# A change to a kernel

A Trainium2 kernel in raw Bass. Each change is traced through the code before it is run; then its result is given, and at the end why.

## The inputs

From the reference program:

~~~python
kernel_name = 'mk_cond_resid_d4_seqx_r8_7f607d'
~~~

The reference program's inputs, by name, type and shape:

~~~text
x: float32 [128, 32, 128]
itok_B_0_2: int32 [128]
itok_Sx32_0_1023: int32 [32, 32]
condB_uprev: float32 [128]
itok_B_0_7: int32 [128]
itok_B_0_15: int32 [128]
mask_SxS_bk0: bool [32, 32]
mask_Sx32_bk1: bool [32, 32]
L0_cond_W1: float32 [128, 32]
L0_cond_b1: float32 [32]
L0_cond_v: float32 [32]
L1_cond_Wq: float32 [128, 128]
L1_cond_bq: float32 [128]
L1_cond_Wk: float32 [128, 128]
L1_cond_bk: float32 [128]
L1_cond_Wv: float32 [128, 128]
L1_cond_bv: float32 [128]
L1_cond_Wo: float32 [128, 128]
L1_cond_bo: float32 [128]
L2_cond_wi: float32 [512, 128]
L2_cond_wo: float32 [128, 512]
L2_cond_common_wi_a: float32 [16, 128]
L2_cond_common_wi_b: float32 [512, 16]
L2_cond_common_wo_a: float32 [16, 512]
L2_cond_common_wo_b: float32 [128, 16]
L2_cond_experts_wi_a: float32 [8, 16, 128]
L2_cond_experts_wi_b: float32 [8, 512, 16]
L2_cond_experts_wo_a: float32 [8, 16, 512]
L2_cond_experts_wo_b: float32 [8, 128, 16]
L3_cond_fc1_w: float32 [512, 128]
L3_cond_fc1_b: float32 [512]
L3_cond_fc2_w: float32 [96, 512]
L3_cond_fc2_b: float32 [96]
L3_cond_experts_w: float32 [16, 32, 512]
L3_cond_experts_b: float32 [16, 32]
~~~

## The kernel

This version passes the check below. Parts that the changes do not touch are left out, as marked.

~~~python
from contextlib import ExitStack
import concourse.bass as bass
from concourse import mybir
F32 = mybir.dt.float32
F32R = mybir.dt.float32r
I32 = mybir.dt.int32
U8 = mybir.dt.uint8
ALU = mybir.AluOpType
ACT = mybir.ActivationFunctionType
AX = mybir.AxisListType
P = 128
B = 128
S = 32
D = 128
Q4 = P // S
G = 4
TOK = G * P
NBLK = B * S // TOK
ROWS = G * Q4
TILES = B // Q4
A0 = 32
TH = 3
H = 16
DH = D // H
HG = 4
H4 = H // HG
F = 512
FC = F // P
RANK = 16
E2 = 8
E3 = 16
# ... lines 32 to 35 left out
LAM_MAX, LAM_RATE, ALPHA = 10.0, 5.0, 2.0
I_TYPE, I_E2, I_E3, I_IDX, I_END = 0, 32, 160, 288, 320
C_SIGN, C_IOTA, C_U, C_HEAD, C_BQ, C_BK, C_FC1B, C_E2, C_E3, C_BO, C_BV, C_B1, C_V, C_IDENT, C_END = (
    0, 32, 64, 96, 100, 104, 108, 112, 113, 114, 115, 116, 117, 117 + P, 117 + 2 * P)
A_W1, A_Q, A_K, A_V, A_O, A_END = 0, 96, 96 + D, 96 + 2 * D, 96 + 3 * D, 96 + 4 * D
R_IA, R_IB, R_OA, R_OB, R_FB, R_END = 0, D, D + F, D + 2 * F, 2 * D + 2 * F, 3 * D + 2 * F
W_EIA, W_EIB, W_EOB, W_FC1, W_EOA, W_I, W_O, W_END = (
    0, P, P + F, 2 * P + F, 2 * P + 2 * F, 2 * P + 3 * F, 2 * P + 4 * F, 2 * P + 5 * F)
N_EIA, N_EIB, N_FC1, N_I, N_END = 0, P, P + F, P + 2 * F, P + 3 * F
EARLY = W_END + R_END + I_END
DMA_ROWS = [r for r in range(ROWS) if r % Q4 != Q4 - 1]
def cond_resid_kernel(nc, xt, xn, ints, bools, cols, attn_w, rank_w, ffn_w, fc2t, e3t, out):
    with ExitStack() as ctx:
        def sb(name, shape, dt=F32):
            return ctx.enter_context(nc.sbuf_tensor(name, shape, dt))
        def bank(name):
            return ctx.enter_context(nc.psum_tensor(name, [P, 512], F32))
        def sem(name):
            return ctx.enter_context(nc.semaphore(name))
        ints_s = sb("ints_s", [P, I_END], I32)
        bools_s = sb("bools_s", [P, 2 * S // 4], I32)
        cols_s = sb("cols_s", [P, C_END])
        attn_s = sb("attn_s", [D, A_END])
# ... lines 59 to 62 left out
        ffn_s = early[:, 0:W_END]
        rank_s = early[0:E3 + 1, W_END:W_END + R_END]
        intf = early[:, W_END + R_END:W_END + R_END + I_END]
        aT, bpair = (early[:, a:b] for a, b in ((EARLY, EARLY + F), (EARLY + F, EARLY + F + 2 * D)))
        bpair = bpair.rearrange("p (k d) -> p k d", k=2)
        ident = cols_s[:, C_IDENT:C_IDENT + P]
        scorer_s = sb("scorer_s", [P, 2])
        vblk = sb("vblk", [P, P])
# ... lines 71 to 73 left out
        ffn_p = parts("ffn", [P, N_END])
        emask = sb("emask", [P, 2])
        weff = sb("weff", [P, E2, FC, D])
        e2i = sb("e2i", [P, B], I32)
# ... lines 78 to 80 left out
        idxm = sb("idxm", [P, S])
        mk = sb("mk", [P, 2 * S])
# ... lines 83 to 86 left out
        lam = sb("lam", [P, TILES])
        sparse = sb("sparse", [P, TILES])
        dense = sb("dense", [P, TILES])
        bias = sb("bias", [P, TILES, S])
        hits = bias
        oh2 = sb("oh2", [P, B])
        oh3 = sb("oh3", [E3 + 1, B])
        e3i = sb("e3i", [P, B], I32)
# ... lines 95 to 100 stand in the diff
        l0e = sb("l0e", [P, G, S])
        l0m, l0d, l0r = sb("l0m", [P, G]), sb("l0d", [P, G]), sb("l0r", [P, G])
        l0c = sb("l0c", [P, G])
        poolP = sb("poolP", [P, G, P])
        x1T = sb("x1T", [D, TOK])
        bqk = sb("bqk", [P, 2])
# ... lines 107 to 117 left out
        x2p = parts("x2", [D, TOK])
# ... lines 119 to 125 left out
        hT = sb("hT", [P, FC, TOK])
        hid = hT
        btmp = hT[:, 0:2, :].rearrange("p c (r s) -> p (c r) s", s=S)
        rw = sb("rw", [P, ROWS, FC, D])
        o_s = sb("o_s", [P, G, D])
        pA0, pA1, pS0, pS1, pV, pB0, pB1, pB2 = (
# ... lines 132 to 143 stand in the diff
        q_ps, k_ps, v_ps = sem("q_ps"), sem("k_ps"), sem("v_ps")
        bqk_sb, q_sb, k_sb, v_sb = sem("bqk_sb"), sem("q_sb"), sem("k_sb"), sem("v_sb")
        sc_begun, sc_ps, sc_sb, mx_sb = sem("sc_begun"), sem("sc_ps"), sem("sc_sb"), sem("mx_sb")
        sub_sb, ex_sb, pt_sb, pv_ps = sem("sub_sb"), sem("ex_sb"), sem("pt_sb"), sem("pv_ps")
        rc_sb, on_sb, o_sb = sem("rc_sb"), sem("on_sb"), sem("o_sb")
        wo_ps, x2_sb, x2h_sb, x2l_sb = sem("wo_ps"), sem("x2_sb"), sem("x2h_sb"), sem("x2l_sb")
        low_ps, low_sb, lowl_sb = sem("low_ps"), sem("low_sb"), sem("lowl_sb")
        hid_ps, hid_sb, rwo_sb = sem("hid_ps"), sem("hid_sb"), [sem("rwo_sb%d" % g) for g in range(G)]
        aT_ps, aT_sb, bpair_sb, weff_ps, weff_sb = (
            sem("aT_ps"), sem("aT_sb"), sem("bpair_sb"), sem("weff_ps"), sem("weff_sb"))
        out_ps, outn_sb, outT_ps = sem("out_ps"), sem("outn_sb"), sem("outT_ps")
        x3_sb, x3b_sb, rwp_sb = sem("x3_sb"), sem("x3b_sb"), sem("rwp_sb")
        x3l_sb, x3t_ps, x3n_sb = sem("x3l_sb"), sem("x3t_ps"), sem("x3n_sb")
        g_ps, g_sb = sem("g_ps"), sem("g_sb")
        rw_sb, fin_ps, res_sb = sem("rw_sb"), sem("fin_ps"), sem("res_sb")
        def at(eng, s, value):
# ... lines 160 to 166 stand in the diff
            def by_token(x):
                return x[:, :].unsqueeze(1).to_broadcast([P, n, S])
            def by_tile(x):
                return x[:, first:last].unsqueeze(2).to_broadcast([P, n, S])
            b, t = bias[:, first:last, :], btmp[:, first:last, :]
            return ((b, by_token(ltab), by_tile(sparse), ALU.mult),
                    (t, by_token(ntab), by_tile(dense), ALU.mult), (b, b, t, ALU.add))
# ... lines 174 to 184 stand in the diff
            def load_xN(i):
                at(sp, pool_ps, i)
                sp.dma_start(xN[:, :, :], xn[i]).then_inc(ld_xN, 16)
            def load_x(i):
                load_xT(i)
                load_xN(i)
            def store(i):
                at(sp, res_sb, i + 1)
# ... lines 193 to 204 stand in the diff
                             fc2t[:, c, :].unsqueeze(1).to_broadcast([P, ROWS, SHARED])).then_inc(ld_rw, 16)
            load_x(2)
            def gather(i):
                for r in DMA_ROWS:
                    if r % Q4 == 0:
                        at(sp, out_ps, G * (i - 1) + r // Q4 + 1)
# ... lines 211 to 217 stand in the diff
            with sp.Fori(3, NBLK) as n:
                load_x(n)
                gather(n - 2)
# ... lines 221 to 223 left out
            gather(NBLK - 1)
            store(NBLK - 2)
            store(NBLK - 1)
# ... lines 227 to 244 stand in the diff
                                   rmax[:, g % 2, :].unsqueeze(2).to_broadcast([P, H, S]),
                                   ALU.subtract).then_inc(sub_sb, 1)
            def biased_x3(i):
                at(pool, x3_sb, 2 * i + 1)
                at(pool, x3t_ps, i)
                pool.tensor_tensor(x3b[:, :].rearrange("p (r s) -> p r s", s=S),
                                   x3T[:, :].rearrange("p (r s) -> p r s", s=S),
                                   fbias[:, bass.ds(ROWS * i, ROWS)].unsqueeze(2).to_broadcast([P, ROWS, S]),
                                   ALU.add).then_inc(x3b_sb, 1)
# ... lines 254 to 261 left out
            def out_weights(i):
                for g in range(G):
                    at(pool, out_ps, G * (i - 1) + g + 1)
                    row = Q4 * g + Q4 - 1
                    e = pool.value_load(e2i[0:1, bass.ds(ROWS * i + row, 1)], min_val=0, max_val=E2 - 1)
                    pool.tensor_copy(rwo[:, row, :, :].rearrange("p c d -> p (c d)"),
                                     weff[:, bass.ds(e, 1), :, :].rearrange("p o c d -> p (o c d)")).then_inc(rwp_sb, 1)
            def weight_lows(to, first, width, n):
# ... lines 270 to 290 stand in the diff
            subtract_max(0, 0)
# ... lines 292 to 298 stand in the diff
            pool.tensor_tensor(*of_dense).then_inc(bias_sb, 1)
            pool.wait_ge(bias_sb, 2)
            pool.tensor_tensor(*both).then_inc(bias_sb, 1)
            def step_of(n):
                at(pool, x3b_sb, n - 1)
                if isinstance(n, int) and n == 1:
                    pool.wait_ge(weff_sb, E2)
# ... lines 306 to 308 left out
                if isinstance(n, int) and n == 1:
                    pool.wait_ge(ld_rw, 16 * N_RW)
# ... lines 311 to 322 left out
            out_weights(NBLK - 1)
            for part in range(G):
                expert_weights(NBLK - 1, part)
# ... lines 326 to 332 stand in the diff
                act.activation(th[:, :], pV[:, 0:P], ACT.Tanh, bias=scorer_s[:, 0:1]).then_inc(th_sb, 1)
            def l0_exps(i):
                at(act, l0_step, L0_STEPS * i + 3)
                act.activation(l0e[:, :, :], l0s[:, :, :], ACT.Exp).then_inc(l0_exp, 1)
            def queries(i):
                at(act, q_ps, i + 1)
                at(act, sc_ps, HG * i)
                act.activation(qT[:, :], pA1[:, :], ACT.Identity, bias=bqk[:, 0:1]).then_inc(q_sb, 1)
            def values(i):
                at(act, v_ps, i + 1)
                for q in range(Q4):
                    part = slice(S * q, S * q + S)
                    act.activation(vb[part, :, :, q, 0:DH].rearrange("p g h d -> p (g h) d"),
                                   pV[part, :].rearrange("p (n d) -> p n d", d=DH), ACT.Copy).then_inc(v_sb, 1)
            def exps(i, g):
                t = G * i + g
                at(act, sub_sb, t + 1)
                at(act, pt_sb, t - 1)
                act.activation(ex[:, g % 2, :, :], sc[:, g % 2, :, :], ACT.Exp).then_inc(ex_sb, 1)
            def relu(i, c):
                at(act, hid_ps, FC * i + c + 1)
                act.activation(hid[:, c, :], [pB1, pB2, pB0, pB1][c][:, :], ACT.Relu).then_inc(hid_sb, 1)
            def gelu(i, c):
                at(act, g_ps, FC * i + c + 1)
                act.activation(hT[:, c, :], GIN[c][:, :], ACT.Gelu,
                               bias=cols_s[:, C_FC1B + c:C_FC1B + c + 1]).then_inc(g_sb, 1)
            def out_rows(i):
                at(act, out_ps, G * (i + 1))
                act.activation(outn[:, :, :].rearrange("p g d -> p (g d)"), pB2[:, :], ACT.Copy).then_inc(outn_sb, 1)
# ... lines 362 to 372 stand in the diff
                act.activation(x2p[0][:, :], x2T[:, :], ACT.Copy).then_inc(x2h_sb, 1)
            def table(n, function):
                at(act, tables, 2 * n - (2 if function is ACT.Exp else 1))
                act.activation(spare[:, :], cols_s[:, C_IOTA:C_IOTA + 1], function).then_inc(tables, 1)
            def weight_highs(to, first, width):
                act.activation(ffn_p[0][:, to:to + width], ffn_s[:, first:first + width], ACT.Copy).then_inc(w_high, 1)
# ... lines 379 to 413 stand in the diff
                if next_block:
                    tanh(n + 1)
                if last is not None:
# ... lines 417 to 445 left out
        def _(pe):
            mm = pe.matmul
            def keep_busy(n, ps, w):
                for _ in range(n):
                    mm(ps[:, :], w[:, 0:P], w[:, 0:TOK], start=True, stop=True)
# ... lines 451 to 457 left out
            def scorer_out(i):
                at(pe, th_sb, i + 1)
                at(pe, q_sb, i)
                mm(pA1[:, 0:P], vblk[:, :], th[:, :], start=True, stop=True).then_inc(s_ps, 1)
            def pooling(i):
                at(pe, ld_xN, 16 * (i + 1))
                at(pe, l0_step, L0_STEPS * (i + 1))
                at(pe, k_sb, i)
                for g in range(G):
                    last = mm(pA0[:, P * g:P * g + P], xN[:, g, :], poolP[:, g, :], start=True, stop=True)
                last.then_inc(pool_ps, 1)
            def project(i, ps, w, done):
                at(pe, x1_sb, i + 1)
                mm(ps[:, :], w[:, :], x1T[:, :], start=True, stop=True).then_inc(done, 1)
            def queries(i):
                project(i, pA1, wq_s, q_ps)
# ... lines 474 to 480 stand in the diff
            def by_head(ps):
                return ps[:, :].rearrange("p (h g t) -> p h g t", h=H4, g=G)
            def scores(i, pair):
                if pair == 0:
                    at(pe, q_sb, i + 1)
                    at(pe, k_sb, i + 1)
                    at(pe, g_sb, FC * (i - 1))
                at(pe, sc_sb, HG * i + 2 * pair)
                pe.sem_inc(sc_begun, 1)
                last = [None, None]
                for g in range(G):
                    for q in range(Q4):
                        row = slice(P * g + S * q, P * g + S * q + S)
                        for u in range(2):
                            k = slice(S * (2 * pair + u), S * (2 * pair + u) + S)
                            last[u] = mm(by_head(pS[u])[S * q:S * q + S, :, g, :], qT[k, row], kb[k, :, row],
                                         start=True, stop=True)
                last[0].then_inc(sc_ps, 1)
                last[1].then_inc(sc_ps, 1)
            def weigh(i, hg):
                at(pe, pt_sb, HG * i + hg + 1)
                if hg == 0:
                    at(pe, v_sb, Q4 * (i + 1))
                if hg == 2:
                    at(pe, on_sb, HG * i + 2)
                w = Q4 * (DH + 1)
                for g in range(G):
                    for h4 in range(H4):
                        at_col = (hg % 2) * G * w + g * w
                        last = mm(pV[S * h4:S * h4 + S, at_col:at_col + w], pt[:, hg % 2, G * h4 + g, :],
                                  vb[:, g, H4 * hg + h4, :, :], start=True, stop=True)
                last.then_inc(pv_ps, 1)
            def attn_out(i):
                at(pe, o_sb, i + 1)
                mm(pV[:, :], wo_s[:, :], oT[:, :, :], start=True, stop=True).then_inc(wo_ps, 1)
# ... lines 516 to 528 left out
            def low(i):
                at(pe, x2h_sb, i + 1)
                at(pe, x3_sb, 2 * i - 1)
                parts3(pB0[:, :], weight(N_EIA), whole(x2p), True, True, (x2l_sb, i + 1)).then_inc(low_ps, 1)
# ... lines 533 to 543 left out
            def out_rows(i):
                at(pe, hid_sb, FC * (i + 1))
                for g in range(G):
                    at(pe, rwo_sb[g], 16 * len(DMA_ROWS) // G * (i + 1))
                    at(pe, rwp_sb, G * i + g + 1)
                    for c in range(FC):
                        for q in range(Q4):
                            tok = slice(P * g + S * q, P * g + S * q + S)
                            last = mm(pB2[S * q:S * q + S, P * g:P * g + P], hid[:, c, tok],
                                      rwo[:, Q4 * g + q, c, :], start=(c == 0), stop=(c == FC - 1))
                    last.then_inc(out_ps, 1)
            def out_turn(i):
                at(pe, outn_sb, i + 1)
                for g in range(G):
                    last = pe.transpose(pB0[:, P * g:P * g + P], outn[:, g, :], ident[:, :])
# ... lines 559 to 585 stand in the diff
                    if c == 2:
                        at(pe, sc_sb, G * NBLK if isinstance(i, int) and i == NBLK - 1 else G * (i + 2))
                    high, low_part = weight(N_FC1, c)
                    mm(GIN[c][:, :], high, x3p[0][:, :], start=True, stop=False)
                    mm(GIN[c][:, :], low_part, x3p[0][:, :], start=False, stop=False)
                at(pe, x3l_sb, i + 1)
                for c in range(FC - 1):
                    mm(GIN[c][:, :], weight(N_FC1, c)[0], x3p[1][:, :], start=False, stop=True).then_inc(g_ps, 1)
                parts3(GIN[FC - 1][:, :], weight(N_FC1, FC - 1), whole(x3p), True, True).then_inc(g_ps, 1)
# ... lines 595 to 613 left out
            def prepare_wi():
                mm(pB0[:, :], factor(R_IA, D), factor(R_IB, F), start=True, stop=True).then_inc(prep_pe, 1)
            def prepare_wo():
                for c in range(FC):
                    last = mm(pB1[:, P * c:P * c + P], factor(R_OA + P * c, P), factor(R_OB, D), start=True, stop=True)
# ... lines 619 to 672 stand in the diff
                if last is not None:
                    token_major(last)
                if next_block:
                    scorer_in(n + 1)
                if last is not None:
# ... lines 678 to 683 stand in the diff
                    scorer_out(n + 1)
                if last is not None:
                    final(last, 2)
                scores(n, 0)
                if last is not None:
# ... lines 689 to 702 left out
                weigh(n, 2)
                out_rows(n - 1)
                weigh(n, 3)
                if next_block:
# ... lines 707 to 712 stand in the diff
                step_of(n, n - 2)
            step_of(NBLK - 1, NBLK - 3, False)
# ... lines 715 to 731 left out
        def _(dve):
            tt, ts, stt = dve.tensor_tensor, dve.tensor_scalar, dve.scalar_tensor_tensor
            def step(ins):
# ... lines 735 to 750 stand in the diff
                n = last - first
                step(tt(masked[:, first:last, :], cols_s[:, C_SIGN:C_SIGN + S].unsqueeze(1).to_broadcast([P, n, S]),
                        neg_c[:, first:last].unsqueeze(2).to_broadcast([P, n, S]), ALU.is_equal))
            def count_tokens(first, last):
# ... lines 755 to 800 stand in the diff
                    at(dve, s_ps, i + 1)
                    stt(l0s[:, :, :], masked[:, bass.ds(G * i, G), :], NEG,
                        pA1[:, 0:P].rearrange("p (g l) -> p g l", g=G), ALU.mult, ALU.add).then_inc(l0_step, 1)
                    at(dve, l0_step, n + 1)
                    dve.tensor_reduce(l0m[:, :], l0s[:, :, :], AX.X, ALU.max).then_inc(l0_step, 1)
                    at(dve, l0_step, n + 2)
                    tt(l0s[:, :, :], l0s[:, :, :], l0m[:, :].unsqueeze(2).to_broadcast([P, G, S]),
                       ALU.subtract).then_inc(l0_step, 1)
                    return
                at(dve, l0_exp, i + 1)
                dve.tensor_reduce(l0d[:, :], l0e[:, :, :], AX.X, ALU.add).then_inc(l0_step, 1)
                at(dve, l0_step, n + 4)
                tt(l0r[:, :], l0d[:, :], cnt[:, bass.ds(G * i, G)], ALU.mult).then_inc(l0_step, 1)
                at(dve, l0_step, n + 5)
                dve.reciprocal(l0c[:, :], l0r[:, :]).then_inc(l0_step, 1)
                at(dve, l0_step, n + 6)
                tt(l0e[:, :, :], l0e[:, :, :], l0c[:, :].unsqueeze(2).to_broadcast([P, G, S]),
                   ALU.mult).then_inc(l0_step, 1)
                at(dve, l0_step, n + 7)
                for q in range(Q4):
                    k = slice(S * q, S * q + S)
                    dve.transpose(poolP[k, :, k], l0e[k, :, :]).then_inc(l0_step, 1)
            def x1(i):
                at(dve, pool_ps, i + 1)
                at(dve, x2_sb, i)
                tt(x1T[:, :], pA0[:, :], xT[:, :], ALU.add).then_inc(x1_sb, 1)
            def keys(i):
                at(dve, k_ps, i + 1)
                stt(kb[:, :, :], pA0[:, :].unsqueeze(1).to_broadcast([P, H4, TOK]), bqk[:, 1:2],
                    cols_s[:, C_HEAD:C_HEAD + H4].unsqueeze(2).to_broadcast([P, H4, TOK]),
                    ALU.add, ALU.mult).then_inc(k_sb, 1)
            def score_max(i, g):
# ... lines 833 to 835 left out
                stt(sc[:, g % 2, :, :].rearrange("p (h g) t -> p h (g t)", h=H4),
                    pS[g % 2][:, :].rearrange("p (h t) -> p h t", h=H4), SCALE,
                    bias[:, bass.ds(G * i, G), :].rearrange("p (o g) t -> p o (g t)", o=1).to_broadcast([P, H4, P]),
                    ALU.mult, ALU.add).then_inc(sc_sb, 1)
# ... lines 840 to 846 left out
            def normalise(i, pair):
# ... lines 848 to 852 left out
                for u in range(2):
                    tt(on[:, :, :, 2 * pair + u, :],
                       sums[:, H * u:H * u + H, 0:DH].rearrange("p (g q) d -> p g q d", q=Q4),
                       rc[:, u, :, :].unsqueeze(3).to_broadcast([P, G, Q4, DH]), ALU.mult).then_inc(on_sb, 1)
# ... lines 857 to 860 left out
            def x2(i):
                at(dve, wo_ps, i + 1)
                stt(x2T[:, :], pV[:, :], bo_eff[:, 0:1], x1T[:, :], ALU.add, ALU.add).then_inc(x2_sb, 1)
            def x2_low(i):
                at(dve, x2h_sb, i + 1)
                tt(x2p[1][:, :], x2T[:, :], x2p[0][:, :], ALU.subtract).then_inc(x2l_sb, 1)
# ... lines 867 to 870 left out
            def mask_low(i):
                at(dve, low_ps, i + 1)
                tt(by_row(lowm), by_row(pB0), rows_of(oh2, i), ALU.mult).then_inc(low_sb, 1)
# ... lines 874 to 876 left out
                tt(lowp[1][:, :], lowm[:, :], lowp[0][:, :], ALU.subtract).then_inc(lowl_sb, 1)
            def x3(i):
                at(dve, outT_ps, i + 1)
                tt(x3T[:, :], pB0[:, :], x2T[:, :], ALU.add).then_inc(x3_sb, 1)
# ... lines 881 to 883 left out
                tt(x3p[1][:, :], x3T[:, :], x3p[0][:, :], ALU.subtract).then_inc(x3l_sb, 1)
            def result(i):
                at(dve, fin_ps, i + 2)
                at(dve, x3n_sb, i + 1)
# ... lines 888 to 919 stand in the diff
            x1(1)
            x2_low(0)
# ... lines 922 to 927 stand in the diff
                    pool_weights(n + 1, 0)
                if last is None:
# ... lines 930 to 952 left out
            x2_low(NBLK - 1)
            mask_low(NBLK - 1)
# ... lines 955 to 965 stand in the diff
    import concourse.bacc as bacc
    from concourse.bass_utils import run_bass_kernel_spmd
# ... lines 968 to 973 left out
        return np.repeat(x.reshape(TILES, Q4).T, S, axis=0)
    x = a["x"]
    ints = np.zeros((P, I_END), np.int32)
# ... lines 977 to 981 left out
    bools = quads(np.concatenate([a["mask_SxS_bk0"], a["mask_Sx32_bk1"]], axis=1)).view(np.int32)
    p = np.arange(P)
    cols = np.zeros((P, C_END), np.float32)
# ... lines 985 to 996 left out
    cols[0:TH * A0, C_B1] = np.tile(a["L0_cond_b1"], TH)
    cols[0:TH * A0, C_V:C_V + P] = np.tile(a["L0_cond_v"][:, None], (TH, P))
    cols[:, C_IDENT:C_END] = np.eye(P)
    attn_w = np.concatenate([np.tile(a["L0_cond_W1"], (1, TH)), a["L1_cond_Wq"].T, a["L1_cond_Wk"].T,
                             a["L1_cond_Wv"].T, by_head(a["L1_cond_Wo"].T)], axis=1)
    rank_w = np.zeros((E3 + 1, R_END), np.float32)
# ... lines 1003 to 1034 left out
~~~

## The check

Each version is built for the chip and then run in the instruction-level simulator with its race detector on. The run must end, and the outputs must be finite and agree with the reference within bounds. A version can fail by a data race, a semaphore race, a deadlock, NaN or inf, wrong values, a read of memory that it has not written, or a refusal by the build. The simulator fills memory that was never written with NaN and refuses most reads of bytes that still belong to an earlier tile. The race detector takes semaphore waits and drains, with what follows from them, as order. Queue order serves between TensorE's matmuls and transposes, except in the row-tile case below; on another engine it does not order a compute instruction's write after an earlier compute instruction's read, whatever the distance. It also counts as data races, when nothing orders them, two engines on one PSUM bank and 32-partition quadrant, reads included; two matmuls from different row tiles of one tiling mode into one bank and quadrant; and two Pool instructions in which different Q7 cores both read or both write the same 16 partitions, the cores being counted from each operand's start partition. A wait on an engine's compute instruction covers its earlier compute instructions. Most reads of SBUF or PSUM bytes last written under another tensor's name are refused, padding included.

## Change 1, to the kernel above

~~~diff
--- before.py
+++ after.py
@@ -95,6 +95,7 @@
         fbias = sb("fbias", [D, B])
         bo_eff = sb("bo_eff", [D, 1])
         spare = sb("spare", [P, 1])
+        under = sb("under", [P, B])
         xT, xN = sb("xT", [D, TOK]), sb("xN", [P, G, D])
         th = sb("th", [P, P])
         l0s = sb("l0s", [P, G, S])
@@ -132,12 +133,16 @@
             bank(n) for n in ("pA0", "pA1", "pS0", "pS1", "pV", "pB0", "pB1", "pB2"))
         pS = [pS0, pS1]
         GIN = [pB1, pB2, pS0, pS1]
-        ld_small, ld_attn, ld_ffn, ld_rw = sem("ld_small"), sem("ld_attn"), sem("ld_ffn"), sem("ld_rw")
+        WOUT = [pB1, pA0, pB0, pB2]
+        ld_cols, ld_ints, ld_bools, ld_scorer, ld_w1 = (
+            sem("ld_cols"), sem("ld_ints"), sem("ld_bools"), sem("ld_scorer"), sem("ld_w1"))
+        ld_attn, ld_rank, ld_ffn, ld_rw = sem("ld_attn"), sem("ld_rank"), sem("ld_ffn"), sem("ld_rw")
         ld_xT, ld_xN, st_out = sem("ld_xT"), sem("ld_xN"), sem("st_out")
         prep = sem("prep")
         w_high, w_low = sem("w_high"), sem("w_low")
         bias_sb = sem("bias_sb")
         prep_act, prep_pe, prep_pool = sem("prep_act"), sem("prep_pe"), sem("prep_pool")
+        ids_sb = sem("ids_sb")
         tables, vblk_sb, busy_sb = sem("tables"), sem("vblk_sb"), sem("busy_sb")
         h_ps, th_sb, s_ps = sem("h_ps"), sem("th_sb"), sem("s_ps")
         l0_step, l0_exp, pool_ps, x1_sb = sem("l0_step"), sem("l0_exp"), sem("pool_ps"), sem("x1_sb")
@@ -160,7 +165,7 @@
             if isinstance(value, int) and value <= 0:
                 return
             eng.wait_ge(s, value)
-        N_SMALL, N_ATTN, N_FFN, N_RW = 5, 2, 2, 1 + FC
+        N_FFN, N_RW = 2, 1 + FC
         PREP_VEC = [0]
         def bias_steps(first, last):
             n = last - first
@@ -174,11 +179,6 @@
         block = ctx.enter_context(nc.Block())
         @block.sync
         def _(sp):
-            sp.dma_start(ints_s[:, :], ints).then_inc(ld_small, 16)
-            sp.dma_start(bools_s[:, :], bools).then_inc(ld_small, 16)
-            sp.dma_start(cols_s[:, :], cols).then_inc(ld_small, 16)
-            for a, b in ((0, TH * A0), (TH * A0, P)):
-                sp.dma_start(scorer_s[a:b, :], cols[0:b - a, C_B1:C_V + 1]).then_inc(ld_small, 16)
             def load_xT(i):
                 at(sp, x1_sb, i)
                 sp.dma_start(xT[:, :], xt[i]).then_inc(ld_xT, 16)
@@ -193,12 +193,12 @@
                 sp.dma_start(out[i], o_s[:, :, :]).then_inc(st_out, 16)
             sp.sem_inc(st_out, 16)
             load_xT(0)
-            for dst, src in ((attn_s, attn_w), (rank_s, rank_w)):
-                sp.dma_start(dst[:, :], src).then_inc(ld_attn, 16)
+            sp.dma_start(attn_s[:, 0:A_Q], attn_w[:, 0:A_Q]).then_inc(ld_w1, 16)
             load_xN(0)
+            sp.dma_start(attn_s[:, A_Q:A_END], attn_w[:, A_Q:A_END]).then_inc(ld_attn, 16)
+            sp.dma_start(rank_s[:, :], rank_w).then_inc(ld_rank, 16)
             for a, b in ((0, W_I), (W_I, W_END)):
                 sp.dma_start(ffn_s[:, a:b], ffn_w[:, a:b]).then_inc(ld_ffn, 16)
-            load_x(1)
             sp.dma_start(e3t_s[:, :, :, :], e3t).then_inc(ld_rw, 16)
             for c in range(FC):
                 sp.dma_start(rw[:, :, c, 0:SHARED],
@@ -211,7 +211,7 @@
                     e = sp.value_load(e2i[0:1, bass.ds(ROWS * i + r, 1)], min_val=0, max_val=E2 - 1)
                     sp.dma_start(rwo[:, r, :, :].rearrange("p c d -> p (c d)"),
                                  weff[:, bass.ds(e, 1), :, :].rearrange("p o c d -> p (o c d)")).then_inc(rwo_sb[r // Q4], 16)
-            sp.wait_ge(prep, P_IDS)
+            sp.wait_ge(ids_sb, IDS_END)
             sp.wait_ge(weff_sb, E2)
             sp.wait_ge(w_low, 3)
             gather(0)
@@ -227,18 +227,59 @@
             sp.wait_ge(st_out, 16 * (NBLK + 1))
         @block.gpsimd
         def _(pool):
-            pool.memset(vblk[:, :], 0.0).then_inc(vblk_sb, 1)
-            pool.memset(poolP[:, :, :], 0.0).then_inc(prep_pool, 1)
+            ids_made = [0]
+            def step(ins):
+                ids_made[0] += 1
+                ins.then_inc(ids_sb, 1)
+                pool.wait_ge(ids_sb, ids_made[0])
+            def wrap(col, width, n):
+                x, t = intf[:, col:col + width], under[:, 0:width]
+                step(pool.tensor_scalar(t, x, 0.0, float(n), ALU.is_lt, ALU.mult))
+                step(pool.tensor_tensor(x, x, t, ALU.add))
+                step(pool.tensor_scalar(x, x, 0.0, float(n - 1), ALU.max, ALU.min))
+            def scorer_blocks():
+                pool.memset(vblk[:, :], 0.0).then_inc(vblk_sb, 1)
+                pool.wait_ge(vblk_sb, 1)
+                pool.wait_ge(ld_scorer, 32)
+                for q in range(Q4):
+                    k = slice(S * q, S * q + S)
+                    pool.tensor_copy(vblk[k, k], scorer_s[k, 1:2].to_broadcast([S, S])).then_inc(vblk_sb, 1)
+                pool.wait_ge(vblk_sb, 1 + Q4)
+            def indices():
+                pool.wait_ge(ld_bools, 16)
+                step(pool.tensor_copy(mk[:, :], bools_s[:, :].bitcast(U8)))
+                pool.wait_ge(prep, P_INTS)
+                wrap(I_IDX, S, S)
+                step(pool.tensor_scalar(idxm[:, :], intf[:, I_IDX:I_IDX + S], 1.0, None, ALU.add))
+                step(pool.tensor_tensor(idxm[:, :], idxm[:, :], mk[:, S:2 * S], ALU.mult))
+                step(pool.tensor_scalar(idxm[:, :], idxm[:, :], -1.0, None, ALU.add))
+                assert ids_made[0] == IDS_IDX
+            def strength():
+                pool.wait_ge(prep_act, 1)
+                step(pool.tensor_scalar(lam[:, :], lam[:, :], LAM_MAX, 2.0, ALU.mult, ALU.min))
+                step(pool.tensor_scalar(sparse[:, :], lam[:, :], 1.0, None, ALU.is_ge))
+                step(pool.tensor_scalar(dense[:, :], lam[:, :], 1.0, None, ALU.is_lt))
+                step(pool.tensor_tensor(dense[:, :], dense[:, :], lam[:, :], ALU.mult))
+                assert ids_made[0] == IDS_LAM
+            def expert_ids():
+                wrap(I_E2, B, E2)
+                wrap(I_E3, B, E3)
+                step(pool.tensor_copy(e3i[:, :], intf[:, I_E3:I_E3 + B]))
+                step(pool.tensor_scalar(oh3[:, :], intf[0:E3 + 1, I_E3:I_E3 + B], cols_s[0:E3 + 1, C_E3:C_E3 + 1],
+                                        None, ALU.is_equal))
+                step(pool.tensor_scalar(oh2[:, :], intf[:, I_E2:I_E2 + B], cols_s[:, C_E2:C_E2 + 1], ALPHA,
+                                        ALU.is_equal, ALU.mult))
+                step(pool.tensor_copy(e2i[:, :], intf[:, I_E2:I_E2 + B]))
+                assert ids_made[0] == IDS_END
+            scorer_blocks()
+            indices()
+            strength()
             pool.memset(vb[:, :, :, :, :], 0.0).then_inc(prep_pool, 1)
-            pool.wait_ge(prep_pool, 2)
+            pool.wait_ge(prep_pool, 1)
             for q in range(Q4):
                 pool.memset(vb[S * q:S * q + S, :, :, q, DH:DH + 1], 1.0).then_inc(prep_pool, 1)
-            pool.wait_ge(vblk_sb, 1)
-            pool.wait_ge(ld_small, 16 * N_SMALL)
-            for q in range(Q4):
-                k = slice(S * q, S * q + S)
-                pool.tensor_copy(vblk[k, k], scorer_s[k, 1:2].to_broadcast([S, S])).then_inc(vblk_sb, 1)
-            pool.wait_ge(vblk_sb, 1 + Q4)
+            pool.wait_ge(prep_pool, 1 + Q4)
+            expert_ids()
             def subtract_max(i, g):
                 at(pool, mx_sb, G * i + g + 1)
                 pool.tensor_tensor(sc[:, g % 2, :, :], sc[:, g % 2, :, :],
@@ -270,21 +311,12 @@
                 at(pool, w_high, n)
                 pool.tensor_tensor(ffn_p[1][:, to:to + width], ffn_s[:, first:first + width],
                                    ffn_p[0][:, to:to + width], ALU.subtract).then_inc(w_low, 1)
-            pool.wait_ge(prep_pool, 2 + Q4)
-            pool.wait_ge(ld_small, 16 * N_SMALL)
-            for hg in range(HG):
-                k = slice(S * hg, S * hg + S)
-                pool.tensor_copy(bqk[k, :], cols_s[k, C_BQ:C_BK + HG].rearrange("p (b a) -> p a b", b=2)[:, hg, :])\
-                    .then_inc(bqk_sb, 1)
-            pool.wait_ge(bqk_sb, HG)
-            weight_lows(N_EIA, W_EIA, P + F, 1)
-            weight_lows(N_FC1, W_FC1, F, 2)
-            pool.wait_ge(w_low, 2)
             halves = cols_s[:, C_HEAD:C_HEAD + H4].rearrange("p (k o) -> p k o", k=2)
             pool.tensor_tensor(emask[:, :], halves[:, :, 0], halves[:, :, 1], ALU.add).then_inc(bpair_sb, 1)
             pool.wait_ge(bpair_sb, 1)
             pool.tensor_tensor(emask[:, :], emask[:, :], emask[:, :], ALU.add).then_inc(bpair_sb, 1)
             pool.wait_ge(bpair_sb, 2)
+            pool.wait_ge(ld_ffn, 16 * N_FFN)
             pool.tensor_tensor(bpair[:, :, :], ffn_s[:, W_EOB:W_FC1].unsqueeze(1).to_broadcast([P, 2, D]),
                                emask[:, :].unsqueeze(2).to_broadcast([P, 2, D]), ALU.mult).then_inc(bpair_sb, 1)
             pool.wait_ge(bpair_sb, 3)
@@ -292,7 +324,9 @@
             subtract_max(0, 1)
             subtract_max(0, 2)
             subtract_max(0, 3)
-            weight_lows(N_I, W_I, F, 3)
+            weight_lows(N_EIA, W_EIA, P + F, 1)
+            weight_lows(N_I, W_I, F, 2)
+            weight_lows(N_FC1, W_FC1, F, 3)
             of_sparse, of_dense, both = bias_steps(G, TILES)
             pool.wait_ge(prep, P_BIAS)
             pool.tensor_tensor(*of_sparse).then_inc(bias_sb, 1)
@@ -326,7 +360,12 @@
             biased_x3(NBLK - 1)
         @block.scalar
         def _(act):
-            act.wait_ge(ld_small, 16 * N_SMALL)
+            act.dma_start(ints_s[:, :], ints).then_inc(ld_ints, 16)
+            act.dma_start(cols_s[:, :], cols).then_inc(ld_cols, 16)
+            for a, b in ((0, TH * A0), (TH * A0, P)):
+                act.dma_start(scorer_s[a:b, :], cols[0:b - a, C_B1:C_V + 1]).then_inc(ld_scorer, 16)
+            act.dma_start(bools_s[:, :], bools).then_inc(ld_bools, 16)
+            act.wait_ge(ld_cols, 16)
             act.activation(lam[:, :], cols_s[:, C_U:C_U + TILES], ACT.Exp, scale=-LAM_RATE).then_inc(prep_act, 1)
             def tanh(i):
                 at(act, h_ps, i + 1)
@@ -362,11 +401,10 @@
             def out_factor():
                 act.wait_ge(aT_ps, 1)
                 act.activation(aT[:, :], pB0[:, :], ACT.Copy).then_inc(aT_sb, 1)
-            def expert_out(u):
-                e, c = 2 * (u // 2), 2 * (u % 2)
-                act.wait_ge(weff_ps, u + 1)
-                act.activation(weff[:, e:e + 2, c:c + 2, :].rearrange("p k c d -> p c k d"),
-                               [pB1, pB2, pB0][u % 3][:, :].rearrange("p (c k d) -> p c k d", c=2, k=2),
+            def expert_out(half, j):
+                act.wait_ge(weff_ps, Q4 * half + j + 1)
+                act.activation(weff[:, 2 * j:2 * j + 2, 2 * half:2 * half + 2, :].rearrange("p k c d -> p c k d"),
+                               WOUT[j][:, :].rearrange("p (c k d) -> p c k d", c=2, k=2),
                                ACT.Copy).then_inc(weff_sb, 1)
             def x2_high(i):
                 at(act, x2_sb, i + 1)
@@ -379,35 +417,48 @@
             def token_major(i):
                 at(act, x3t_ps, i + 1)
                 act.activation(x3n[:, :], pB0[:, :], ACT.Copy).then_inc(x3n_sb, 1)
-            act.wait_ge(prep_pool, 2 + Q4)
+            def next_x():
+                act.wait_ge(x1_sb, 1)
+                act.dma_start(xT[:, :], xt[1]).then_inc(ld_xT, 16)
+                act.wait_ge(pool_ps, 1)
+                act.dma_start(xN[:, :, :], xn[1]).then_inc(ld_xN, 16)
+            for hg in range(HG):
+                k = slice(S * hg, S * hg + S)
+                act.activation(bqk[k, :], cols_s[k, C_BQ:C_BK + HG].rearrange("p (b a) -> p a b", b=2)[:, hg, :],
+                               ACT.Copy).then_inc(bqk_sb, 1)
+            act.wait_ge(ld_scorer, 32)
             tanh(0)
             l0_exps(0)
-            act.wait_ge(ld_ffn, 16 * N_FFN)
-            weight_highs(N_EIA, W_EIA, P + F)
-            weight_highs(N_FC1, W_FC1, F)
             act.wait_ge(prep, P_COUNT)
             act.activation(ltab[:, :], ctab[:, :], ACT.Ln).then_inc(prep_act, 1)
+            next_x()
             act.wait_ge(bqk_sb, HG)
             queries(0)
+            act.activation(spare[:, :], cols_s[:, C_IOTA:C_IOTA + 1], ACT.Exp).then_inc(prep_act, 1)
+            act.wait_ge(prep_act, 3)
+            act.wait_ge(prep_pool, 1 + Q4)
+            values(0)
+            act.wait_ge(ld_ffn, 16 * N_FFN)
+            exps(0, 0)
+            out_factor()
+            exps(0, 1)
+            tanh(1)
+            weight_highs(N_EIA, W_EIA, P + F)
             act.wait_ge(prep, P_PRODUCTS)
             weight_highs(N_I, W_I, F)
-            tanh(1)
-            values(0)
-            out_factor()
-            exps(0, 0)
-            expert_out(0)
-            exps(0, 1)
-            expert_out(1)
             exps(0, 2)
-            expert_out(2)
-            expert_out(3)
+            weight_highs(N_FC1, W_FC1, F)
+            expert_out(0, 0)
+            expert_out(0, 1)
             exps(0, 3)
-            expert_out(4)
-            expert_out(5)
+            expert_out(0, 2)
+            expert_out(0, 3)
             l0_exps(1)
-            expert_out(6)
+            expert_out(1, 0)
+            expert_out(1, 1)
+            expert_out(1, 2)
+            expert_out(1, 3)
             x2_high(0)
-            expert_out(7)
             def step_of(n, last, next_block=True):
                 queries(n)
                 table(n, ACT.Exp)
@@ -474,7 +525,7 @@
             def keys(i):
                 project(i, pA0, wk_s, k_ps)
             def values(i):
-                at(pe, th_sb, min(i + 2, NBLK) if isinstance(i, int) else i + 2)
+                at(pe, th_sb, (1 if i == 0 else min(i + 2, NBLK)) if isinstance(i, int) else i + 2)
                 for g in range(G):
                     last = mm(pV[:, P * g:P * g + P], x1T[:, P * g:P * g + P], wv_s[:, :], start=True, stop=True)
                 last.then_inc(v_ps, 1)
@@ -559,27 +610,38 @@
                 last.then_inc(outT_ps, 1)
             def out_factor():
                 pe.wait_ge(ld_ffn, 16 * N_FFN)
-                pe.wait_ge(prep, P_PRODUCTS + 2)
+                pe.wait_ge(prep, P_PRODUCTS)
                 for c in range(FC):
                     last = pe.transpose(pB0[:, P * c:P * c + P], ffn_s[:, W_EOA + P * c:W_EOA + P * c + P],
                                         ident[:, :])
                 last.then_inc(aT_ps, 1)
-            def expert_out(u):
-                j, ps = u // 2, [pB1, pB2, pB0][u % 3]
-                if u == 0:
-                    pe.wait_ge(bpair_sb, 3)
+            def base_out(half, j):
+                if half == 0 and j == 0:
+                    pe.wait_ge(prep, P_WO)
+                if half == 0 and j == 1:
+                    pe.wait_ge(k_sb, 1)
+                if half == 0 and j == 2:
                     pe.wait_ge(aT_sb, 1)
-                at(pe, weff_sb, u - 2)
-                first = 2 * (u % 2)
+                if half == 0 and j == 3:
+                    pe.wait_ge(prep, P_FBIAS)
+                if half == 1:
+                    pe.wait_ge(weff_sb, j + 1)
+                first = 2 * half
                 base = ffn_s[:, W_O + P * first:W_O + P * first + 2 * P]
-                mm(ps[:, :], ident[:, :],
+                mm(WOUT[j][:, :], ident[:, :],
                    base.rearrange("p (c d) -> p c d", c=2).unsqueeze(2).to_broadcast([P, 2, 2, D]),
                    start=True, stop=False)
+            def pairs_out(half):
+                if half == 0:
+                    pe.wait_ge(bpair_sb, 3)
                 for c in range(2):
-                    k = slice(S * j, S * j + S)
-                    last = mm(ps[:, 2 * P * c:2 * P * c + 2 * P], aT[k, P * (first + c):P * (first + c) + P],
-                              bpair[k, :, :], start=False, stop=(c == 1))
-                last.then_inc(weff_ps, 1)
+                    for j in range(Q4):
+                        k = slice(S * j, S * j + S)
+                        first = P * (2 * half + c)
+                        last = mm(WOUT[j][:, 2 * P * c:2 * P * c + 2 * P], aT[k, first:first + P],
+                                  bpair[k, :, :], start=False, stop=(c == 1))
+                        if c == 1:
+                            last.then_inc(weff_ps, 1)
             def fc1(i):
                 at(pe, x3_sb, 2 * (i + 1))
                 for c in range(FC - 1):
@@ -619,54 +681,56 @@
                 last.then_inc(prep_pe, 1)
                 mm(pB2[:, 0:1], wo_s[:, :], cols_s[:, C_BV:C_BV + 1], start=True, stop=True).then_inc(prep_pe, 1)
             def prepare_last_bias():
-                pe.wait_ge(prep, P_E3)
+                pe.wait_ge(ids_sb, IDS_END)
                 mm(pB2[:, P:P + B], rank_s[:, R_FB:R_END], oh3[:, :], start=True, stop=True).then_inc(prep_pe, 1)
             pe.wait_ge(busy_sb, 1)
-            keep_busy(36, pS0, x2p[0])
-            pe.wait_ge(ld_small, 16 * N_SMALL)
-            pe.wait_ge(ld_attn, 16 * N_ATTN)
+            keep_busy(8, pS0, x2p[0])
+            pe.wait_ge(ld_w1, 16)
             pe.sem_inc(fin_ps, 1)
             scorer_in(0)
-            prepare_wi()
+            keep_busy(1, pS0, x2p[0])
             pe.wait_ge(vblk_sb, 1 + Q4)
             scorer_out(0)
+            keep_busy(6, pS0, x2p[0])
+            pooling(0)
+            pe.wait_ge(ld_attn, 16)
+            keys(0)
+            queries(0)
+            values(0)
+            pe.wait_ge(ld_rank, 16)
+            pe.wait_ge(ld_cols, 16)
+            prepare_wi()
             prepare_wo()
-            keep_busy(14, pS0, x2p[0])
-            pe.wait_ge(prep_pool, 2 + Q4)
-            pooling(0)
+            keep_busy(2, pS0, x2p[0])
+            scores(0, 0)
             prepare_last_bias()
-            queries(0)
-            keys(0)
+            keep_busy(3, pA0, x2p[0])
+            base_out(0, 0)
+            base_out(0, 1)
+            scores(0, 1)
+            out_factor()
+            pe.wait_ge(v_sb, Q4)
             scorer_in(1)
-            values(0)
-            out_factor()
-            keep_busy(4, pS0, x2p[0])
-            scores(0, 0)
-            keep_busy(4, pA0, x2p[0])
-            expert_out(0)
+            base_out(0, 2)
+            pe.wait_ge(th_sb, 2)
+            weigh(0, 0)
             scorer_out(1)
-            scores(0, 1)
-            expert_out(1)
-            keep_busy(2, pA0, x2p[0])
-            weigh(0, 0)
-            expert_out(2)
-            expert_out(3)
-            keep_busy(2, pA0, x2p[0])
+            base_out(0, 3)
+            pairs_out(0)
             weigh(0, 1)
-            expert_out(4)
-            keep_busy(2, pA0, x2p[0])
+            base_out(1, 0)
+            base_out(1, 1)
             weigh(0, 2)
-            expert_out(5)
-            keep_busy(2, pA0, x2p[0])
+            base_out(1, 2)
+            base_out(1, 3)
             weigh(0, 3)
-            expert_out(6)
-            keep_busy(2, pA0, x2p[0])
+            pairs_out(1)
             attn_out(0)
-            expert_out(7)
+            keep_busy(2, pS0, x2p[0])
             pooling(1)
             def step_of(n, last, next_block=True):
                 if last is None:
-                    pe.wait_ge(w_low, 3)
+                    pe.wait_ge(w_low, 1)
                 low(n - 1)
                 queries(n)
                 keys(n)
@@ -678,6 +742,7 @@
                     final(last, 0)
                     final(last, 1)
                 else:
+                    pe.wait_ge(w_low, 2)
                     hidden(n - 1, 0)
                     hidden_expert(n - 1, 0)
                 if next_block:
@@ -707,6 +772,8 @@
                     pooling(n + 1)
                 out_turn(n - 1)
                 attn_out(n)
+                if last is None:
+                    pe.wait_ge(w_low, 3)
                 fc1(n - 1)
             step_of(1, None)
             with pe.Fori(2, NBLK - 1) as n:
@@ -735,16 +802,13 @@
                 PREP_VEC[0] += 1
                 ins.then_inc(prep, 1)
                 dve.wait_ge(prep, PREP_VEC[0])
-            def wrap(col, width, n):
-                x, t = intf[:, col:col + width], btmp[:, 0:4, :].rearrange("p a b -> p (a b)")[:, 0:width]
-                step(ts(t, x, 0.0, float(n), ALU.is_lt, ALU.mult))
-                step(tt(x, x, t, ALU.add))
-                step(ts(x, x, 0.0, float(n - 1), ALU.max, ALU.min))
             def prepare_pooling():
-                dve.wait_ge(ld_small, 16 * N_SMALL)
+                dve.wait_ge(ld_ints, 16)
                 step(dve.tensor_copy(intf[:, :], ints_s[:, :]))
+                assert PREP_VEC[0] == P_INTS
                 step(ts(cnt[:, :], intf[:, I_TYPE:I_TYPE + TILES], 0.0, None, ALU.is_equal))
                 step(stt(neg_c[:, :], intf[:, I_TYPE:I_TYPE + TILES], 1.0, cnt[:, :], ALU.is_equal, ALU.subtract))
+                dve.wait_ge(ld_cols, 16)
                 mask_tokens(0, G)
                 count_tokens(0, G)
             def mask_tokens(first, last):
@@ -755,46 +819,32 @@
                 c = cnt[:, first:last]
                 step(dve.tensor_reduce(c, masked[:, first:last, :], AX.X, ALU.add))
                 step(ts(c, c, -1.0, float(S), ALU.mult, ALU.add))
-            def prepare_ids():
-                step(dve.tensor_copy(e3i[:, :], intf[:, I_E3:I_E3 + B]))
-                step(ts(oh3[:, :], intf[0:E3 + 1, I_E3:I_E3 + B], cols_s[0:E3 + 1, C_E3:C_E3 + 1], None, ALU.is_equal))
-                assert PREP_VEC[0] == P_E3
-                step(ts(oh2[:, :], intf[:, I_E2:I_E2 + B], cols_s[:, C_E2:C_E2 + 1], ALPHA, ALU.is_equal, ALU.mult))
-                step(dve.tensor_copy(e2i[:, :], intf[:, I_E2:I_E2 + B]))
-                assert PREP_VEC[0] == P_IDS
-            def prepare_hits():
-                step(dve.tensor_copy(mk[:, :], bools_s[:, :].bitcast(U8)))
-                wrap(I_IDX, S, S)
-                step(stt(idxm[:, :], intf[:, I_IDX:I_IDX + S], 1.0, mk[:, S:2 * S], ALU.add, ALU.mult))
-                step(ts(idxm[:, :], idxm[:, :], -1.0, None, ALU.add))
+            def prepare_counts():
+                dve.wait_ge(ids_sb, IDS_IDX)
                 step(tt(hits[:, :, :], idxm[:, :].unsqueeze(1).to_broadcast([P, S, S]),
                         cols_s[:, C_IOTA:C_IOTA + S].unsqueeze(2).to_broadcast([P, S, S]), ALU.is_equal))
-            def prepare_counts():
                 step(dve.tensor_reduce(ntab[:, :], hits[:, :, :], AX.X, ALU.add))
                 step(ts(ctab[:, :], ntab[:, :], 1.0, None, ALU.max))
                 assert PREP_VEC[0] == P_COUNT
-            def prepare_strength():
                 step(ts(ztab[:, :], ntab[:, :], -0.5, -2 * NEG, ALU.add, ALU.mult))
                 step(ts(ntab[:, :], mk[:, 0:S], -1.0, None, ALU.add))
-                dve.wait_ge(prep_act, 1)
-                step(ts(lam[:, :], lam[:, :], LAM_MAX, 2.0, ALU.mult, ALU.min))
-                step(ts(sparse[:, :], lam[:, :], 1.0, None, ALU.is_ge))
-                step(stt(dense[:, :], lam[:, :], 1.0, lam[:, :], ALU.is_lt, ALU.mult))
             def prepare_bias():
                 dve.wait_ge(prep_act, 2)
+                dve.wait_ge(ids_sb, IDS_LAM)
                 step(tt(ltab[:, :], ltab[:, :], ztab[:, :], ALU.min))
                 for args in bias_steps(0, G):
                     step(tt(*args))
                 assert PREP_VEC[0] == P_BIAS
-            def prepare_products():
+            def prepare_product(first, ps, n):
+                dve.wait_ge(prep_pe, n)
+                dve.wait_ge(ld_ffn, 16 * N_FFN)
+                w = ffn_s[:, first:first + F]
+                step(stt(w, ps[:, :], ALPHA, w, ALU.mult, ALU.add))
+            def prepare_biases():
                 dve.wait_ge(prep_pe, 4)
-                dve.wait_ge(ld_ffn, 16 * N_FFN)
-                for first, ps in ((W_I, pB0), (W_O, pB1)):
-                    w = ffn_s[:, first:first + F]
-                    step(stt(w, ps[:, :], ALPHA, w, ALU.mult, ALU.add))
-                assert PREP_VEC[0] == P_PRODUCTS
                 step(tt(bo_eff[:, :], pB2[:, 0:1], cols_s[:, C_BO:C_BO + 1], ALU.add))
                 step(dve.tensor_copy(fbias[:, :], pB2[:, P:P + B]))
+                assert PREP_VEC[0] == P_FBIAS
             def pool_weights(i, part):
                 n = L0_STEPS * i
                 if part == 0:
@@ -888,32 +938,33 @@
                 at(dve, st_out, 16 * (i + 1))
                 tt(o_s[:, :, :].rearrange("p g d -> p (g d)"), pB2[:, :], x3n[:, :], ALU.add).then_inc(res_sb, 1)
             dve.memset(x2p[0][:, :].bitcast(F32), 1.0).then_inc(busy_sb, 1)
+            dve.memset(poolP[:, :, :], 0.0).then_inc(busy_sb, 1)
+            dve.wait_ge(busy_sb, 2)
             prepare_pooling()
-            prepare_hits()
-            wrap(I_E2, B, E2)
             pool_weights(0, 0)
+            pool_weights(0, 1)
             prepare_counts()
-            pool_weights(0, 1)
-            wrap(I_E3, B, E3)
-            prepare_ids()
             x1(0)
-            prepare_strength()
-            prepare_products()
-            prepare_bias()
             dve.wait_ge(bqk_sb, HG)
             keys(0)
-            mask_tokens(G, TILES)
+            prepare_bias()
             score_max(0, 0)
             score_max(0, 1)
+            prepare_product(W_O, pB1, 2)
+            assert PREP_VEC[0] == P_WO
+            prepare_product(W_I, pB0, 1)
+            assert PREP_VEC[0] == P_PRODUCTS
             turn(0, 0)
-            count_tokens(G, TILES)
+            prepare_biases()
             score_max(0, 2)
             turn(0, 1)
             score_max(0, 3)
+            mask_tokens(G, TILES)
+            count_tokens(G, TILES)
             turn(0, 2)
             normalise(0, 0)
+            pool_weights(1, 0)
             turn(0, 3)
-            pool_weights(1, 0)
             normalise(0, 1)
             pool_weights(1, 1)
             x2(0)
@@ -922,6 +973,8 @@
             def step_of(n, last, next_block=True):
                 if last is not None:
                     x2_low(n - 1)
+                if last is None:
+                    dve.wait_ge(ids_sb, IDS_END)
                 mask_low(n - 1)
                 keys(n)
                 if next_block:
@@ -955,11 +1008,15 @@
             result(NBLK - 2)
             x3(NBLK - 1)
             result(NBLK - 1)
-P_COUNT = 18
-P_E3 = 23
-P_IDS = 25
-P_PRODUCTS = 32
-P_BIAS = 38
+IDS_IDX = 7
+IDS_LAM = 11
+IDS_END = 21
+P_INTS = 1
+P_COUNT = 9
+P_BIAS = 15
+P_WO = 16
+P_PRODUCTS = 17
+P_FBIAS = 19
 L0_STEPS = 11
 def kernel(**inputs):
     import numpy as np
~~~

### Trace

1. The hunks in order.
- New tensor `under` [P, B]; `WOUT = [pB1, pA0, pB0, pB2]`; `ld_small` is split into five semaphores; `ld_rank` and `ids_sb` are new.
- SP: the small loads leave, `attn_s` loads in two parts, `load_x(1)` goes, and the gather waits on `ids_sb`.
- Pool: takes over `wrap`, the index work, strength and expert ids; the `bqk` copies leave; `weight_lows` is reordered.
- ACT: issues the small DMAs, `next_x` and the `bqk` copies; one more `spare` write; `expert_out(half, j)`.
- PE: `values` wait, `base_out`, `pairs_out`, a new prologue, staged `w_low` waits.
- DVE: preparation is shortened, `poolP` memset added, prologue reordered; new constants.

2. Do the Pool counts match? `indices`: 1 + 3 + 3 = 7 = IDS_IDX. `strength`: 4 more gives 11. `expert_ids`: 3 + 3 + 4 gives 21. All three agree. Each `step` waits for its own increment, so the Pool steps are serial.

3. Do the DVE counts match? `intf` copy 1, `cnt` 2, `neg_c` 3, mask 4, count 5 and 6, hits 7, `ntab` 8, `ctab` 9 = P_COUNT. Then `ztab` 10, `ntab` 11, `ltab` 12, three bias steps 15 = P_BIAS. W_O 16, W_I 17, biases 18 and 19. All agree.

4. Are the new Pool operands legal? All are SBUF tensors, so the PSUM ban on GpSimd is not touched. The `scalar_tensor_tensor` forms were split into `tensor_scalar` and `tensor_tensor`. Whether Pool accepts `is_equal`, `is_lt` or a pointer scalar: the Trainium skill does not say, and no printed line decides it. `under` is written by the first step of `wrap` before the second reads it. `oh3` reads `cols_s`; `strength` has waited on `prep_act` 1, which follows `act.wait_ge(ld_cols, 16)`.

5. Is `busy_sb` raced? PE waits for 1; DVE increments twice. Both increments come from one engine's queue, and the value 1 belongs to the `x2p[0]` memset. `poolP` is ordered for PE through `l0_step` 11, after `dve.wait_ge(busy_sb, 2)`.

6. `ld_xT` and `ld_xN` now have two issuers. SP issues block 0. ACT issues `xt[1]` after `x1_sb` 1 and `xn[1]` after `pool_ps` 1. SP `load_x(2)` waits for `x1_sb` 2 and `pool_ps` 2. `pooling(1)` waits for `ld_xN` 32, so the loads stay one at a time. The wait on `ld_xT` sits in `scorer_in`, which is left out.

7. pV in the prologue. `values(0)` waits `th_sb` 1, so tanh(0) has read pV. `scorer_in(1)` follows `pe.wait_ge(v_sb, Q4)`, and `weigh(0, 0)` follows `pe.wait_ge(th_sb, 2)`. Both overwrites are closed by those lines.

8. pB0. `prepare_wi` writes it, DVE reads it at step 17, and `out_factor` waits `prep` P_PRODUCTS = 17. ACT copies it to `aT`, and `base_out(0, 2)` waits `aT_sb` 1. For half 1, `weff_sb` j + 1 marks `expert_out(0, j)`, the read of the same bank. pB1: `base_out(0, 0)` waits P_WO = 16, the DVE read of pB1 and write of W_O. pA0: `scores(0, 0)` has waited `k_sb` 1 before `keep_busy(3, pA0, ...)`.

9. `pairs_out` uses row tile j for bank `WOUT[j]`, so four row tiles write four different banks. `weff_ps` runs 1 to 4 for half 0 and 5 to 8 for half 1, matching `Q4 * half + j + 1`. Each bank opens with `start=True` over 512 columns, and no other start lands in it before `pairs_out`. `pooling(1)` then overwrites pA0, which `expert_out(1, 1)` reads at `weff_sb` 6. Its printed waits are `ld_xN`, `l0_step` 22 and `k_sb` 1. `l0_step` 22 follows `l0_exp` 2, and `l0_exps(1)` stands before `expert_out(1, 1)` on ACT, so it does not cover that read. `attn_out(0)` waits `o_sb` 1, whose producer is partly left out; DVE's own waits on ACT before it pass `ex_sb` 4 at most, also earlier on ACT. No printed line orders the read of pA0 before `pooling(1)`: a possible race, met late in the prologue.

10. pB2 in the middle of the prologue. `prepare_wo` writes `pB2[:, 0:1]`, `prepare_last_bias` writes `pB2[:, P:P + B]`, DVE reads both after `prep_pe` 4, and `base_out(0, 3)` waits P_FBIAS = 19. That order holds.

11. Is there a cycle in the ACT order `exps(0, 0)`, `out_factor()`, `exps(0, 1)`, `tanh(1)`? `out_factor` on ACT needs `aT_ps`, which needs PE past `scores(0, 1)` and `prep` 17. `scores(0, 1)` waits `sc_sb` 2, given by `score_max(0, 1)`. DVE reaches 17 after it, needing only `prep_pe` 2 and `ld_ffn`. PE's `prepare_last_bias` needs `ids_sb` 21, which Pool reaches before any `subtract_max`. `turn(0, 0)` needs exps(0, 0). `score_max(0, 2)` needs `scores(0, 1)` and, by left-out lines, probably the exp of slot 0. `weigh(0, 0)` needs `th_sb` 2 and `pt_sb` 1, both reachable. `base_out(0, 3)` needs 19, after `turn(0, 0)`. `exps(0, 2)` needs `pt_sb` 1. No cycle appears.

12. `spare` gains a write followed by `act.wait_ge(prep_act, 3)`, which orders it before `table`. `prep_act` values 1 and 2 keep their meaning.

13. `ntab` and `hits`. `hits` aliases `bias`; steps 7 and 8 finish before the bias steps. `mk` is read at step 11 after `ids_sb` 7. Pool's `wrap(I_IDX)` writes `intf` columns 288 to 320 after `prep` 1, while DVE reads columns 0 to 32, which are disjoint. Pool's later bias steps read `sparse` and `dense`, its own serial writes.

14. Weights. `weight_highs` order EIA, I, FC1 matches `weight_lows` 1, 2, 3, and PE waits 1 before `low`, 2 before `hidden`, 3 before `fc1`. The W_I copy follows `prep` 17. `masked` and `cnt` for tiles 4 onward are written at steps 20 to 22, before `pool_weights(1, 0)`.

15. pA1 and `scorer_out(1)`: it waits `q_sb` 1, so ACT's read of pA1 is done. `queries(0)` on PE waits `x1_sb` 1, after the DVE read of pA1. `x1(1)` reads pA0 after `pool_ps` 2 only; since `pooling(1)` is unordered with `expert_out(1, 1)`, that DVE read is also unordered with ACT's read of the same bank, because `x2(0)` waits only `wo_ps` 1.

16. Weighing. In the old code the `weff` banks were pB1, pB2 and pB0, and `low` waited `x2h_sb`. The change adds pA0 to the set. ACT reads pA0 in `expert_out(1, 1)`, and PE writes it in `pooling(1)` with no wait on `weff_sb` 6. Every ACT instruction that PE's printed waits reach (`l0_exps(1)` at the latest) comes before that read. The lines behind `o_sb` are left out, but the ACT code around them is printed and has no producer of it. The missing order exists on every schedule, so the detector is expected to report it. A refusal of a Pool operation at build would come earlier but has no printed support. The forecast is a data race on bank pA0.

Verdict before the run: it fails with a data race (chance of passing: 14 in 100).

### Result

The version failed with a data race.

~~~text
PsumBankConflict: PSUM bank conflict (core 0): PE WRITE(pA0) and the earlier Activation READ(pA0) both use PSUM bank 0, partitions 0-31, and nothing orders them: the earlier instruction is Activation instruction #37 and engine PE is only synchronized with Activation instructions through #35.
Prior Instruction I-2261 : ACT Activation wait:S[weff_ps]>=6 out=[dt.float32@weff_set+1280:[[4096, 128], [128, 2], [512, 2], [1, 128]]] in=[dt.float32@pA0_set:[[512, 128], [1, 512]], 0, 1, 0] func=ActivationFunctionType.Copy  update:S[weff_sb]++1
Current Instruction I-2732 :  PE Matmult wait:S[k_sb]>=1 out=[dt.float32@pA0_set:[[512, 128], [1, 128]]] in=[dt.float32@poolP_set:[[512, 128], [1, 128]], dt.float32@xN_set:[[512, 128], [1, 128]]] start_tensor_calc=True stop_tensor_calc=True tile_size=(128, 128) tile_position=(0, 0) 
~~~

## Trying a fix

Step 9 found this fault. Activation #37 (I-2261) is `expert_out(1, 1)`, waiting `weff_ps` 6 and raising `weff_sb` to 6; I-2732 is `pooling(1)`, and PE's synchronization stops at #35. Waiting for `weff_sb` 6 there also orders the `x1(1)` read of step 15.

~~~diff
--- before.py
+++ after.py
@@ -728,4 +728,5 @@
             attn_out(0)
             keep_busy(2, pS0, x2p[0])
+            pe.wait_ge(weff_sb, Q4 + 2)
             pooling(1)
             def step_of(n, last, next_block=True):
~~~

The wait counts four copies of half 0 and two of half 1, so the ACT read of pA0 ends before PE writes it. `pairs_out(1)` already stands earlier on PE, and `l0_exps(1)` needs nothing from `pooling(1)`, so no cycle appears. The other three banks are next written after `low(0)` has waited for `x2h_sb`. A second fault hidden later in the first block, around left-out lines, is the main risk. Chance of passing: 73 in 100.

The patched version failed with a data race.

~~~text
RaceCondition: Single-core race (core 0)
WRITE(x2_h) without proper synchronization with prior op READ(x2_h) which is PE instruction #206, but this WRITE is only synchronized with PE instructions through #204.
Prior Instruction I-2728 :  PE Matmult out=[dt.float32@pS0_set:[[512, 128], [1, 512]]] in=[dt.float32r@x2_h_set:[[512, 128], [1, 512]], dt.float32r@x2_h_set:[[512, 128], [1, 128]]] start_tensor_calc=True stop_tensor_calc=True tile_size=(128, 128) tile_position=(0, 0) 
Current Instruction I-2267 : ACT Activation wait:S[x2_sb]>=1 out=[dt.float32r@x2_h_set:[[512, 128], [1, 512]]] in=[dt.float32@x2T_set:[[512, 128], [1, 512]], 0, 1, 0] func=ActivationFunctionType.Copy  update:S[x2h_sb]++1
~~~

### A second try, on top of the first

The first fault is gone; another one that it hid now shows. Prior I-2728 is PE #206, reading x2_h and writing pS0; current I-2267 is `x2_high(0)`, which waits `x2_sb` 1 and is synchronized with PE through #204. The change replaced `keep_busy(2, pA0, x2p[0])` before `attn_out(0)` by `keep_busy(2, pS0, x2p[0])` after it. `attn_out(0)` is one matmul and raises `wo_ps`; `x2(0)` waits for that and raises `x2_sb`. So #204 is `attn_out(0)`, and #205 and #206 are the two fillers, which no wait of ACT reaches. The fillers must read `x2p[0]` before `wo_ps` rises. Moving them ahead of `attn_out(0)` does this without a semaphore; every other printed `keep_busy` already stands earlier.

~~~diff
--- before.py
+++ after.py
@@ -726,6 +726,6 @@
             weigh(0, 3)
             pairs_out(1)
+            keep_busy(2, pS0, x2p[0])
             attn_out(0)
-            keep_busy(2, pS0, x2p[0])
             pe.wait_ge(weff_sb, Q4 + 2)
             pooling(1)
~~~

Both fillers now precede the matmul that raises `wo_ps`, so `x2_sb` 1 covers their reads. Their pS0 writes stay safe: `weigh(0, 3)` has waited `pt_sb` 4, and `turn(0, 3)` follows `score_max(0, 2)`, the last reader of pS0, on DVE. No semaphore count changes. A third fault could still stand in the first loop step, where `btmp` shares bytes with `hT` and the deciding lines are left out. Chance of passing: 77 in 100.

The patched version passed the check.

The run bears out both orders: the fillers end before `x2_high(0)` writes, and `pooling(1)` follows the ACT read of pA0. The patch cures both faults in the simulator (the patched version was not run on a chip). It gives up the overlap of `pooling(1)` with that copy, and fillers between `attn_out(0)` and `pooling(1)`. "must read `x2p[0]` before `wo_ps` rises" is too strong: `x2_high(0)` could wait for an increment on the last filler. That `turn` raises `pt_sb` rested on left-out lines.

## Why change 1 failed

The first fault falls under the Trainium skill, "PSUM — Partial Sum Buffer": two engines on one bank and quadrant need a semaphore between them. Before the change the expert banks were pB1, pB2 and pB0, so the wait for `k_sb` covered `keys`, the last reader of pA0. On the chip `weff` could receive wrong values if the two accesses overlapped, or if the write came first (not run).

The second fault needs another rule: a wait on an engine's compute instruction covers its earlier compute instructions and none behind it. Before the change each filler that read `x2p[0]` stood ahead of `attn_out(0)`, so the wait for `x2_sb` covered all of them.

The trace in hindsight. Step 9 decided the first run, by the real cause. Step 15 is false in "reads pA0 after `pool_ps` 2 only": `x1(1)` also waits `x2_sb` 1. The missing order between the two reads that it names stands regardless, since `x2_sb` 1 reaches no ACT instruction from `expert_out(1, 1)` on, and the patched version closes it through `weff_sb` 6. Step 1 is false in "`ld_small` is split into five semaphores": four replace it (`ld_cols`, `ld_ints`, `ld_bools`, `ld_scorer`), and `ld_w1` counts a part of the load that `ld_attn` counted before.

No step examined the added `keep_busy(2, pS0, x2p[0])` after `attn_out(0)`, which the second run reported, although all its lines are printed. Steps 6, 7, 9, 11 and 16 rested partly on left-out lines. The build accepted the Pool operations of step 4, and the patched version shows no deadlock in the order of step 11 in the simulator.

To carry over. When a change adds a PSUM bank to the set a stage writes and another engine drains, find the next access to that bank, in a quadrant that the drain reads, by any other engine, and check that a wait at or before it on its engine reaches, directly or through other engines, that drain's own increment, or that of a later compute instruction or of an explicit `drain()` behind it on the draining engine. When a change moves an instruction behind the one that signals, check also what it reads: the signal no longer covers that read.
